# A change to a kernel

A Trainium2 kernel in raw Bass. Each change is traced through the code before it is run; then its result is given, and at the end why.

## The inputs

The reference program's inputs, by name, type and shape:

~~~text
x: float32 [3125, 256]
src: int32 [50000]
dst: int32 [50000]
L0_gnn_weight: float32 [256, 256]
L0_gnn_attn_l: float32 [4, 64]
L0_gnn_attn_r: float32 [4, 64]
L0_ffn_attention_mask: float32 [8, 1, 1, 128]
L0_ffn_wr: float32 [256, 1]
L0_ffn_br: float32 [1]
L0_ffn_w1: float32 [256, 1024]
L0_ffn_b1: float32 [1024]
L0_ffn_w2: float32 [1024, 256]
L0_ffn_b2: float32 [256]
L1_gnn_W: float32 [256, 256]
L1_gnn_b: float32 [256]
L1_ffn_W_fx: float32 [256, 512]
L1_ffn_b_fx: float32 [512]
L1_ffn_W_x: float32 [256, 512]
L1_ffn_b_x: float32 [512]
L1_ffn_W_slice: float32 [64, 64]
L1_ffn_b_slice: float32 [64]
L1_ffn_W_q: float32 [64, 64]
L1_ffn_W_k: float32 [64, 64]
L1_ffn_W_v: float32 [64, 64]
L1_ffn_W_out: float32 [512, 256]
L1_ffn_b_out: float32 [256]
L1_ffn_temperature: float32 [1, 8, 1, 1]
L2_gnn_W: float32 [256, 256]
L2_gnn_b: float32 [256]
L2_ffn_router_w: float32 [8, 256]
L2_ffn_w1: float32 [8, 256, 256]
L2_ffn_b1: float32 [8, 256]
L2_ffn_w2: float32 [8, 256, 256]
L2_ffn_b2: float32 [8, 256]
L3_gnn_W: float32 [256, 8, 32]
L3_gnn_att_src: float32 [8, 32]
L3_gnn_att_dst: float32 [8, 32]
L3_gnn_bias: float32 [256]
L3_ffn_Wr: float32 [256, 8]
L3_ffn_br: float32 [8]
L3_ffn_W1: float32 [8, 256, 512]
L3_ffn_b1: float32 [8, 512]
L3_ffn_W2: float32 [8, 512, 256]
L3_ffn_b2: float32 [8, 256]
L3_ffn_gamma: float32 [256]
L3_ffn_beta: float32 [256]
~~~

## The kernel

This version passes the check below. Parts that the changes do not touch are left out, as marked.

~~~python
import concourse.bass as bass
from concourse import mybir
from contextlib import ExitStack
F32 = mybir.dt.float32
I32 = mybir.dt.int32
BF16 = mybir.dt.bfloat16
ALU = mybir.AluOpType
ACT = mybir.ActivationFunctionType
AX = mybir.AxisListType
ds = bass.ds
P = 128
D = 256
# ... lines 13 to 15 left out
NT = (N_NODES + P - 1) // P
REST = N_NODES - (NT - 1) * P
CH = 5
NC = NT // CH
CW = CH * P
HALF = CW // 2
ROW = 264
W3 = 3 * D
ET = 392
# ... lines 25 to 35 left out
BIG_NUM = 3.0e38
GROUPS = SLOTS // GRP
# ... lines 38 to 48 stand in the diff
    j = sum(g >= d for d in DONE_AT) - 1
    return j, g - DONE_AT[j] if j >= 0 else -1
# ... lines 51 to 64 left out
class Chain:
    def __init__(self, sem):
        self.sem, self.done, self.turn = sem, 0, 0
    def mark(self, ins):
        ins.then_inc(self.sem, 1)
        self.done += 1
    def sync(self, eng):
        eng.wait_ge(self.sem, self.turn + self.done)
    def step(self, eng, ins):
        self.mark(ins)
        self.sync(eng)
    def enter(self, i, per):
        self.turn, self.first = i * per, self.done
    def leave(self, n, per):
        assert self.done - self.first == per, (self.done - self.first, per)
        self.done, self.turn = self.first + n * per, 0
def build(nc, a, out):
    ctx = ExitStack()
    with ctx:
        def sb(name, shape, dt=F32):
            return ctx.enter_context(nc.sbuf_tensor(name, shape, dt))
        sems = {}
        def sem(name):
            if name not in sems:
                sems[name] = ctx.enter_context(nc.semaphore(name))
            return sems[name]
        X = sb("X", [P, NT * D])
        ACC = sb("ACC", [P, NT * ROW])
# ... lines 93 to 95 left out
        WA = sb("WA", [P, 4096])
        WB = sb("WB", [P, 4096])
        WG = sb("WG", [P, KB * 272])
        SW = sb("SW", [P, CH * 512])
        OH = sb("OH", [P, 2 * GRP * P])
        SRCI = sb("SRCI", [P, SLOTS + GRP * NG], I32)
        DREL = sb("DREL", [P, SLOTS + GRP * NG])
        WROW = sb("WROW", [1, 512], I32)
# ... lines 104 to 111 stand in the diff
        ST6 = sb("ST6", [P, NT * 6])
        MEAN = sb("MEAN", [P, NT])
        VAR = sb("VAR", [P, NT])
# ... lines 115 to 119 left out
        DINV = sb("DINV", [P, NT])
        DEG = sb("DEG", [P, NT])
# ... lines 122 to 127 stand in the diff
        CSTB = sb("CSTB", [P, 13 * D])
        B1 = sb("B1", [P, 16])
        PB = [ctx.enter_context(nc.psum_tensor(f"PB{i}", [P, 512], F32)) for i in range(8)]
        HT2 = sb("HT2", [P, 4 * CW])
# ... lines 132 to 138 left out
        SPLIT = BIG[:, 0:NT * W3 // 2].bitcast(BF16)
        REST1 = SW[:, 0:2 * D]
# ... lines 141 to 157 stand in the diff
        slot_dstf = SW[:, 1536:2048]
        ADS = SMALL[:, 0:4 * NT]
        SEL16, SELGE, HCNT = SMALL[:, 400:416], SMALL[:, 420:420 + 2 * NT], SMALL[:, 475:475 + NT]
        SCORE = SMALL[:, 500:500 + NT]
        ST10 = SMALL[:, 600:600 + 12 * CH]
        def pairs(c, k):
            at = 680 + c % 2 * 60 + k * 2 * CH
# ... lines 165 to 193 left out
        line = Chain(sem("dve_line"))
# ... lines 195 to 208 left out
        def _(sp):
            with nc.allow_non_contiguous_dma(reason="edge index columns"):
                sp.dma_start(IDN[:, 0:NT], a["dst"][0:NT * P].rearrange("(t p) -> p t", p=P)).then_inc(sem("ld_idn"), 16)
            sp.dma_start(dst2, a["dst"].rearrange("(p c) -> p c", p=P)).then_inc(sem("ld_dst"), 16)
            wg = WG[:, :].rearrange("p (b c) -> p b c", b=KB)
            sp.dma_start(wg[:, :, 0:D], a["L0_gnn_weight"].rearrange("(b p) c -> p b c", p=P)).then_inc(sem("ld_w0"), 16)
            sp.dma_start(CSTB[:, 0:D], a["L0_gnn_attn_l"].rearrange("h d -> (h d)").partition_broadcast(P)).then_inc(sem("ld_w0"), 16)
            sp.dma_start(CSTB[:, D:2 * D], a["L0_gnn_attn_r"].rearrange("h d -> (h d)").partition_broadcast(P)).then_inc(sem("ld_w0"), 16)
# ... lines 217 to 220 left out
            def store_table(st):
                for c in range(NC):
                    sp.wait_ge(sem("rows"), rows_before(st) + AHEAD + (c + 1) * CH)
                    sp.dma_start(table[c * CW:(c + 1) * CW, :].rearrange("(t p) c -> p t c", p=P),
                                 ACC[:, c * CH * ROW:(c + 1) * CH * ROW].rearrange("p (t c) -> p t c", c=ROW)).then_inc(sem("table_stored"), 16)
# ... lines 226 to 232 left out
            sp.dma_start(WA[:, 0:KB * 1024].rearrange("p (b c) -> p b c", b=KB), a["L0_ffn_w1"].rearrange("(b p) c -> p b c", p=P)).then_inc(sem("ld_f0"), 16)
            sp.dma_start(WB[:, 0:8 * D].rearrange("p (b c) -> p b c", b=8), a["L0_ffn_w2"].rearrange("(b p) c -> p b c", p=P)).then_inc(sem("ld_f0"), 16)
            with nc.allow_non_contiguous_dma(reason="bias columns"):
                sp.dma_start(B1[:, 0:8], a["L0_ffn_b1"].rearrange("(b p) -> p b", p=P)).then_inc(sem("ld_f0"), 16)
            sp.dma_start(CSTB[:, 2 * D:3 * D], a["L0_ffn_b2"].partition_broadcast(P)).then_inc(sem("ld_f0"), 16)
            sp.dma_start(CSTB[:, 3 * D:4 * D], a["L0_ffn_wr"].rearrange("a b -> (a b)").partition_broadcast(P)).then_inc(sem("ld_f0"), 16)
            sp.dma_start(SLF[:, 15:16], a["L0_ffn_br"].partition_broadcast(P)).then_inc(sem("ld_f0"), 16)
            for n, name in ((4, "L1_gnn_b"), (5, "L2_gnn_b"), (6, "L3_gnn_bias"), (7, "L3_ffn_gamma"), (8, "L3_ffn_beta")):
                sp.dma_start(CSTB[:, n * D:(n + 1) * D], a[name].partition_broadcast(P)).then_inc(sem("ld_bias"), 16)
# ... lines 242 to 244 left out
            sp.dma_start(WA[:, 1024:2048].rearrange("p (b c) -> p b c", b=KB), a["L1_ffn_W_fx"].rearrange("(b p) c -> p b c", p=P)).then_inc(sem("ld_t1"), 16)
            sp.dma_start(WA[0:64, 2048:4096].rearrange("p (h c) -> p h c", h=8), a["L1_ffn_W_xT"].rearrange("(h p) c -> p h c", p=64)).then_inc(sem("ld_t1"), 16)
            for n, name in enumerate(("W_slice", "W_q", "W_k", "W_v")):
                sp.dma_start(WB[0:64, 64 * n:64 * n + 64], a["L1_ffn_" + name]).then_inc(sem("ld_t1"), 16)
            sp.dma_start(WB[0:64, 256:2304].rearrange("p (h c) -> p h c", h=8), a["L1_ffn_W_out"].rearrange("(h p) c -> p h c", p=64)).then_inc(sem("ld_t1"), 16)
# ... lines 250 to 260 left out
            for j in range(NC):
                for t in range(CH):
                    sp.wait_ge(sem(f"t1_sws{t}"), 16 * (j + 1))
                sp.dma_start(SWT[:, j * CH * 512:(j + 1) * CH * 512].rearrange("p (t c) -> p t c", c=512),
                             swtab[j * CW:(j + 1) * CW, :].rearrange("(t p) c -> p t c", p=P)).then_inc(sem("t1_swl"), 16)
# ... lines 266 to 271 left out
            sp.dma_start(WA[:, :].rearrange("p (e b c) -> p e b c", e=8, b=KB), a["L2_ffn_w1"].rearrange("e (b p) c -> p e b c", p=P)).then_inc(sem("ld_m2"), 16)
            sp.dma_start(WB[:, :].rearrange("p (e b c) -> p e b c", e=8, b=KB), a["L2_ffn_w2"].rearrange("e (b p) c -> p e b c", p=P)).then_inc(sem("ld_m2"), 16)
# ... lines 274 to 281 left out
            sp.dma_start(CSTB[:, 0:D], a["L3_gnn_att_src"].rearrange("h d -> (h d)").partition_broadcast(P)).then_inc(sem("ld_wg"), 16)
            sp.dma_start(CSTB[:, D:2 * D], a["L3_gnn_att_dst"].rearrange("h d -> (h d)").partition_broadcast(P)).then_inc(sem("ld_wg"), 16)
# ... lines 284 to 294 left out
            for k in range(2):
                sp.dma_start(WB[:, k * 1024:(k + 1) * 1024].rearrange("p (b c) -> p b c", b=4),
                             one("L3_ffn_W2", k).rearrange("e (b p) c -> p (e b) c", p=P)).then_inc(sem("ld_f3b"), 16)
                sp.dma_start(CSTB[:, k * D:(k + 1) * D], one("L3_ffn_b2", k).rearrange("e c -> (e c)").partition_broadcast(P)).then_inc(sem("ld_f3b"), 16)
# ... lines 299 to 306 left out
        def _(g):
            g.iota(IOTA[:, :], pattern=[[1, P]], base=0, channel_multiplier=0, allow_small_or_imprecise_dtypes=True).then_inc(sem("cst"), 1)
            g.iota(IOTAP[:, :], pattern=[[P, 4]], base=0, channel_multiplier=1, allow_small_or_imprecise_dtypes=True).then_inc(sem("cst"), 1)
            g.memset(ONES[:, :], 1.0).then_inc(sem("cst"), 1)
            g.wait_ge(sem("cst"), 3)
            g.affine_select(out=IDENT[:, :], in_=ONES[:, :], compare_op=ALU.is_equal, fill=0.0, base=0,
                            pattern=[[-1, P]], channel_multiplier=1).then_inc(sem("cst"), 1)
            g.affine_select(out=EARLIER[:, :], in_=ONES[:, :], compare_op=ALU.is_gt, fill=0.0, base=0,
# ... lines 315 to 325 stand in the diff
                                     in_offset=bass.IndirectOffsetOnAxis(ap=SLI[:, k:k + 1], axis=0)).then_inc(sem("ld_slots"), 16)
                g.indirect_dma_start(out=slot_dst[:, k * P:(k + 1) * P], out_offset=None, in_=a["dst"].rearrange("(t e) -> t e", e=P),
                                     in_offset=bass.IndirectOffsetOnAxis(ap=SLI[:, k:k + 1], axis=0)).then_inc(sem("ld_slots"), 16)
            def gather_slots(tb, st, ring, width, rows):
                if st == "a1":
                    g.wait_ge(sem("slots_ready"), 1)
                g.wait_ge(sem("table_stored"), (GNNS.index(tb) + 1) * NC * 16)
                for n in range(SLOTS):
# ... lines 334 to 337 left out
                    g.indirect_dma_start(out=ring[:, k * width:(k + 1) * width], out_offset=None, in_=rows,
                                         in_offset=bass.IndirectOffsetOnAxis(ap=SRCI[:, n:n + 1], axis=0)).then_inc(sem(f"slot_in{q}"), 16)
# ... lines 340 to 342 left out
            with g.Fori(0, NC) as c:
                g.wait_ge(sem("a3_out"), c + 1)
                acc = ACC[:, ds(c * CH * ROW, CH * ROW)].rearrange("p (t c) -> p t c", c=ROW)[:, :, 0:D]
                g.tensor_tensor(acc, acc, CSTB[:, 6 * D:7 * D].unsqueeze(1).to_broadcast([P, CH, D]), ALU.add).then_inc(sem("a3_biased"), 1)
# ... lines 347 to 353 stand in the diff
                pe.wait_ge(sem("xt"), tiles_before(st) + AHEAD + n + 1 - (1 if j == 0 else banks))
                for b in range(KB):
                    mm = pe.transpose(PB[bank + j % banks][:, b * P:(b + 1) * P], XS[:, j * D + b * P:j * D + (b + 1) * P], IDENT[:, :])
                mm.then_inc(sem("tp"), 1)
            def project(st, width):
                pe.sem_inc(sem(f"{st}_mm"), AHEAD)
                def body(c, more):
                    for j in range(CH):
                        at = ahead(c, j, 2, more)
# ... lines 363 to 367 left out
                        for b in range(KB):
                            mm = pe.matmul(PB[2 + j][:, 0:width], XT[:, b * CW + j * P:b * CW + (j + 1) * P],
                                           WG[:, b * GW:b * GW + width], start=(b == 0), stop=(b == KB - 1))
                        mm.then_inc(sem(f"{st}_mm"), 1)
# ... lines 372 to 390 stand in the diff
                    pe.wait_ge(sem("g0_xt"), t)
                for k, buf in ((0, FROM_COL), (1, FROM_ROW)):
                    for b in range(KB):
                        mm = pe.transpose(PB[k][:, b * P:(b + 1) * P], buf[:, t * D + b * P:t * D + (b + 1) * P], IDENT[:, :])
# ... lines 395 to 415 left out
            def ffn(st, w1, w2, ready1, ready2):
                pe.sem_inc(sem(f"{st}_hid"), AHEAD)
                def body(c, more):
                    pe.wait_ge(sem("xt"), tiles_before(st) + AHEAD + c * CH + CH)
                    pe.wait_ge(*ready1)
                    for h in range(8):
                        n = c * 8 + h
                        pe.wait_ge(sem(f"{st}_act"), AHEAD + n + 1 - 2)
# ... lines 424 to 431 left out
                    pe.wait_ge(sem(f"{st}_act"), AHEAD + c * 8 + 8)
                    pe.wait_ge(*ready2)
                    for j in range(CH):
                        n = c * CH + j
                        pe.wait_ge(sem(f"{st}_out"), AHEAD + n + 1 - (1 if j == 0 else 2))
# ... lines 437 to 443 left out
            def select(k):
# ... lines 445 to 447 left out
                else:
                    pe.matmul(PB[6][:, 0:NT], EARLIER[:, :], SELGE[:, NT:2 * NT], start=True, stop=True)
                    mm = pe.matmul(PB[6][:, 64:64 + 2 * NT], ONES[:, :], SELGE, start=True, stop=True)
                mm.then_inc(sem("sel_whole"), 1)
            def chosen_ffn(st):
                def hidden(c, h):
# ... lines 454 to 485 stand in the diff
                                pe.transpose(PB[0][:, k * P:(k + 1) * P], slot_srcf[:, k * P:(k + 1) * P], IDENT[:, :])
                                pe.transpose(PB[7][:, k * P:(k + 1) * P], slot_dstf[:, k * P:(k + 1) * P], IDENT[:, :])
                                mm = pe.matmul(PB[6][0:1, k * P:(k + 1) * P], SLF[:, 4 + k:5 + k], IDENT[:, :], start=True, stop=True)
# ... lines 489 to 512 stand in the diff
                wide = n < DONE_AT[0] * GRP
# ... lines 514 to 518 left out
                for k in range(n, n + 2):
                    r, h = k % BODY, k // GRP % 2 * GRP + k % GRP
                    to = bank[:, k % 2 * D:(k % 2 + 1) * D]
                    if st == "a1":
                        mm = pe.matmul(to, OH[:, h * P:(h + 1) * P], G[:, r * ROW:r * ROW + D], start=True, stop=True)
                    else:
                        for part in range(3):
# ... lines 526 to 531 stand in the diff
                pe.wait_ge(sem("rows"), rows_before("g1") + AHEAD + NT)
                for b in range(KB):
# ... lines 534 to 540 left out
                pe.sem_inc(sem("a1_mm"), BODY)
                pe.sem_inc(sem(f"{st}_tok"), AHEAD)
# ... lines 543 to 584 left out
                pe.matmul(PB[1][0:64, :], ONES[0:1, 0:64], RN, start=True, stop=True).then_inc(sem(f"{st}_tokens"), 1)
# ... lines 586 to 609 left out
                for n in range(NT):
                    if n > 1:
                        pe.wait_ge(sem(f"{st}_out"), n - 1)
# ... lines 613 to 619 left out
            def sums_and_experts():
                pe.sem_inc(sem("a2_mm"), BODY)
# ... lines 622 to 763 left out
            ffn("f3", WA, WB, (sem("ld_f3a"), 16 * 4), (sem("f3_weights"), 1))
        @block.scalar
        def _(act):
            with nc.allow_non_contiguous_dma(reason="edge index columns"):
                act.dma_start(IDN[:, NT:2 * NT], a["src"][0:NT * P].rearrange("(t p) -> p t", p=P)).then_inc(sem("ld_idn"), 16)
            act.sem_inc(sem("xt"), AHEAD)
# ... lines 770 to 772 left out
            def to_xt(st, c, j, bank=0, banks=2):
                act.wait_ge(sem("tp"), tiles_before(st) + AHEAD + c * CH + j + 1)
                act.activation(XT[:, :].rearrange("p (b n) -> p b n", b=KB)[:, :, j * P:(j + 1) * P],
                               PB[bank + j % banks][:, 0:D].rearrange("p (b n) -> p b n", b=KB), ACT.Copy).then_inc(sem("xt"), 1)
# ... lines 777 to 792 left out
            def ffn(st, func, root=None):
                act.sem_inc(sem(f"{st}_act"), AHEAD)
                def body(c, more, first=False):
                    for h in range(8):
# ... lines 797 to 800 left out
                        ins.then_inc(sem(f"{st}_act"), 1)
# ... lines 802 to 815 left out
            def root(st, c):
                act.wait_ge(sem("chunk_var"), ROOT_AT[st, c])
                if st == "g0":
                    to, what = pairs(c, 1), pairs(c, 0)
                else:
                    to, what = T1[:, c * CH:(c + 1) * CH], VAR[:, c * CH:(c + 1) * CH]
                act.activation(to, what, ACT.Sqrt).then_inc(sem("chunk_std"), 1)
            def applied(t):
# ... lines 824 to 826 left out
                for k, buf in ((0, FROM_COL), (1, FROM_ROW)):
                    at = k * CH + j
# ... lines 829 to 849 left out
            for c in range(NC):
                act.wait_ge(sem("g0_logit"), c + 1)
                at = ADS[:, c * CH * 4:(c + 1) * CH * 4]
                act.activation(at, at, ACT.Exp).then_inc(sem("g0_exp"), 1)
                if c + 1 < NC:
                    g0_chunk(c + 1)
                root("f0", c)
# ... lines 857 to 863 stand in the diff
                    k = 2 + 2 * (h % 2)
                    for s in range(2):
                        ins = act.activation(HT[:, h * CW + s * HALF:h * CW + (s + 1) * HALF], PB[k + s][:, 0:HALF], ACT.Gelu_apprx_tanh, bias=B1[:, h:h + 1])
                    ins.then_inc(sem(f"{st}_act"), 1)
# ... lines 868 to 907 left out
            def parts_of(st, n):
                act.wait_ge(sem("rows"), rows_before(st) + AHEAD + n + 1)
                act.activation(SPLIT[:, n * W3:n * W3 + D], tile(ACC, n, D, ROW), ACT.Copy).then_inc(sem(f"{st}_hi"), 1)
# ... lines 911 to 931 left out
            act.sem_inc(sem(f"{st}_z"), 1)
# ... lines 933 to 936 left out
            def exps(g, r):
                act.wait_ge(sem(f"{st}_z"), g + 2)
                act.activation(G[:, r * GRP * ROW:(r + 1) * GRP * ROW].rearrange("p (k c) -> p k c", c=ROW)[:, :, D:D + 8],
                               TMP[:, (r % 2) * 64:(r % 2 + 1) * 64].rearrange("p (k h) -> p k h", k=GRP), ACT.Exp).then_inc(sem(f"{st}_exp"), 1)
# ... lines 941 to 963 left out
        @block.vector
        def _(v):
# ... lines 966 to 995 stand in the diff
            def chunk(buf, c, w=D, stride=D):
                return buf[:, ds(c * CH * stride, CH * stride)].rearrange("p (t c) -> p t c", c=stride)[:, :, 0:w]
# ... lines 998 to 1013 left out
            def ln_apply(st, c, j, keep):
                t = c * CH + j
                v.wait_ge(sem("tp"), tiles_before(st) + AHEAD + t + 1 - CH)
                v.tensor_scalar(XS[:, j * D:(j + 1) * D], tile(X, t), MEAN[:, ds(t, 1)], RSTD[:, ds(t, 1)],
                                ALU.subtract, ALU.mult).then_inc(sem("xs"), 1)
                if keep:
                    line.mark(v.tensor_scalar(tile(X, t), tile(X, t), ONEP[:, ds(t, 1)], NMR[:, ds(t, 1)], ALU.mult, ALU.add))
            def attention_columns(dst, left, right, w, done):
# ... lines 1022 to 1025 left out
                v.sem_inc(sem(done), 1)
            def project(st, width, scaled):
                def body(c, more):
                    for j in range(CH):
                        at = ahead(c, j, 3, more)
# ... lines 1031 to 1040 left out
                        ins.then_inc(sem("rows"), 1)
                for j in range(3):
# ... lines 1043 to 1049 stand in the diff
                line.mark(v.tensor_tensor(mean, s6[:, 1, :], s6[:, 4, :], ALU.add))
                line.step(v, v.tensor_tensor(sq, s6[:, 2, :], s6[:, 5, :], ALU.add))
# ... lines 1052 to 1078 left out
            def head_logits(c):
# ... lines 1080 to 1089 left out
                v.tensor_tensor(al3, al3, top.unsqueeze(2).to_broadcast([P, CH, 4]), ALU.subtract).then_inc(sem("g0_logit"), 1)
# ... lines 1091 to 1098 left out
            def head_means(c):
                for j in range(CH):
                    t = c * CH + j
                    v.tensor_tensor(XS[:, j * D:(j + 1) * D].rearrange("p (h d) -> p h d", h=4), PB[2 + j][:, 0:D].rearrange("p (h d) -> p h d", h=4),
                                    ADS[:, t * 4:t * 4 + 4].unsqueeze(2).to_broadcast([P, 4, 64]), ALU.mult).then_inc(sem("g0_out"), 1)
# ... lines 1104 to 1111 left out
            def scores(c):
                own_scale("f0", c)
                for j in range(CH):
                    t = c * CH + j
                    line.mark(v.scalar_tensor_tensor(OH[:, 1024:1024 + D], tile(X, t), MEAN[:, t:t + 1], CSTB[:, 3 * D:4 * D], ALU.subtract, ALU.mult,
                                                     accum_out=SCORE[:, t:t + 1]))
# ... lines 1118 to 1123 left out
            for c in range(NC):
# ... lines 1125 to 1128 left out
                if c + 1 < NC:
                    gathered_scale(c + 1)
# ... lines 1131 to 1138 stand in the diff
            line.step(v, v.tensor_tensor(COEF[:, :], SCORE, T2[:, :], ALU.add))
            INTS, HI, LO, NEG = SMALL[:, 820:845].bitcast(I32), SMALL[:, 850:875], SMALL[:, 880:905], SMALL[:, 910:935]
            TURN, SURE = SMALL[:, 940:965], SMALL[:, 970:995]
# ... lines 1142 to 1151 left out
            line.step(v, v.tensor_scalar(SURE, LO, -2.0, 65535.0, ALU.mult, ALU.add))
            line.mark(v.tensor_tensor(TURN, TURN, NEG, ALU.mult))
            line.step(v, v.tensor_tensor(SURE, SURE, NEG, ALU.mult))
# ... lines 1155 to 1161 stand in the diff
                if k == 4:
                    line.mark(v.tensor_scalar(TURN, HI, FLOOR, 65536.0, ALU.is_gt, ALU.mult))
                    line.step(v, v.tensor_scalar(SURE, HI, FLOOR, -131072.0, ALU.is_lt, ALU.mult))
                    line.step(v, v.tensor_tensor(TURN, TURN, SURE, ALU.add))
                    line.mark(v.tensor_tensor(LO, LO, TURN, ALU.add))
                    line.step(v, v.memset(FLOOR, 0.0))
# ... lines 1168 to 1176 stand in the diff
                line.step(v, v.tensor_tensor(FLOOR, FLOOR, STEP, ALU.add))
            line.mark(v.tensor_scalar(SELGE[:, 0:NT], LO, FLOOR, None, ALU.is_gt))
            v.tensor_scalar(SELGE[:, NT:2 * NT], LO, FLOOR, None, ALU.is_equal).then_inc(sem("sel_part"), 1)
# ... lines 1180 to 1182 left out
            line.step(v, v.tensor_reduce(MET, PB[6][:, 64:64 + NT], AX.X, ALU.add))
            line.step(v, v.tensor_tensor_scan(SURE, TURN, TURN, 0.0, ALU.add, ALU.bypass))
            line.step(v, v.tensor_tensor(SURE, SURE, TURN, ALU.subtract))
            line.step(v, v.tensor_tensor(SURE, SURE, PB[6][:, 0:NT], ALU.add))
# ... lines 1187 to 1203 stand in the diff
                    v.tensor_copy(DREL[:, 0:SLOTS], PB[7][:, 0:SLOTS])
                    v.memset(SRCI[:, SLOTS:], 0)
                    v.memset(DREL[:, SLOTS:], -1.0)
                    v.tensor_copy(WROW[:, :], PB[6][0:1, 0:512]).then_inc(sem("slots_ready"), 1)
                    v.wait_ge(sem("slots_ready"), 1)
                    for j in range(3):
                        ln_apply("g1", 0, j, False)
# ... lines 1211 to 1237 stand in the diff
                    line.step(v, v.scalar_tensor_tensor(SMALL[:, 160:160 + NT - 1], IOTA[:, 0:NT - 1], 1.0, SMALL[:, 128:128 + NT - 1], ALU.add, ALU.add))
                    rank = SMALL[:, 160:160 + NT - 1].unsqueeze(1).to_broadcast([P, 4, NT - 1])
# ... lines 1240 to 1269 left out
                    line.step(v, v.tensor_tensor(le, rank, NAT.unsqueeze(2).to_broadcast([P, 4, NT - 1]), ALU.is_le))
                    line.step(v, v.tensor_reduce(SLF[:, 0:4], le, AX.X, ALU.add))
# ... lines 1272 to 1278 stand in the diff
                    line.mark(v.tensor_copy(slot_srcf, slot_src))
                    line.step(v, v.tensor_copy(slot_dstf, slot_dst))
# ... lines 1281 to 1287 stand in the diff
                    v.tensor_scalar(tile(ACC, t, D, ROW), PB[2 + t % CH][:, 0:D], DINV[:, t:t + 1], None, ALU.mult).then_inc(sem("rows"), 1)
                def rest(t):
                    v.wait_ge(sem("rows"), rows_before(st) + AHEAD + t + 1)
                    v.wait_ge(sem(f"{st}_hi"), t + 1)
                    v.tensor_tensor(REST1[:, (t % 2) * D:(t % 2 + 1) * D], tile(ACC, t, D, ROW), SPLIT[:, t * W3:t * W3 + D], ALU.subtract).then_inc(sem(f"{st}_rest"), 1)
                def low(t):
                    v.wait_ge(sem(f"{st}_rest"), t + 1)
                    v.wait_ge(sem(f"{st}_mid"), t + 1)
                    v.tensor_tensor(SPLIT[:, t * W3 + 2 * D:t * W3 + 3 * D], REST1[:, (t % 2) * D:(t % 2 + 1) * D], SPLIT[:, t * W3 + D:t * W3 + 2 * D],
                                    ALU.subtract).then_inc(sem(f"{st}_lo"), 1)
# ... lines 1298 to 1311 left out
            def onehot(st, g):
                oh = OH if st == "a1" else OHB
                v.wait_ge(sem(f"{st}_mm"), BODY + max(0, (g - 1) * GRP))
                v.tensor_tensor(oh[:, g % 2 * GRP * P:(g % 2 + 1) * GRP * P].rearrange("p (k n) -> p k n", k=GRP),
                                IOTA[:, :].unsqueeze(1).to_broadcast([P, GRP, P]),
                                DREL[:, g * GRP:(g + 1) * GRP].unsqueeze(2).to_broadcast([P, GRP, P]), ALU.is_equal).then_inc(sem(f"{st}_oh"), 1)
            def add_pair(st, n):
                bank = PB[n // 2 % (8 if n < DONE_AT[0] * GRP else 2)]
                v.wait_ge(sem(f"{st}_mm"), BODY + n + 2)
                for k in range(n, n + 2):
                    row = v.snap(slot_rows[k % GRP], min_val=0, max_val=(NT - 1) * ROW)
                    v.wait_ge(sem(f"{st}_acc"), BODY + k)
                    dst = ACC[:, ds(row, D)]
                    v.tensor_tensor(dst, dst, bank[:, k % 2 * D:(k % 2 + 1) * D], ALU.add).then_inc(sem(f"{st}_acc"), 1)
# ... lines 1326 to 1352 left out
            def gcn_table(st, bias):
# ... lines 1354 to 1357 left out
                else:
                    for t in range(NT):
# ... lines 1360 to 1364 left out
                        v.tensor_scalar(tile(ACC, t, D, ROW), PB[2 + t % CH][:, 0:D], DINV[:, t:t + 1], None, ALU.mult).then_inc(sem("rows"), 1)
# ... lines 1366 to 1391 left out
            v.sem_inc(sem("bn"), NT)
# ... lines 1393 to 1695 left out
            def body(i, end):
                for q in range(NG):
# ... lines 1698 to 1703 left out
                    for k in range(GRP):
# ... lines 1705 to 1713 left out
                        dst = ACC[:, ds(row, ROW)]
# ... lines 1715 to 1863 left out
~~~

## The check

Each version is built for the chip and then run in the instruction-level simulator with its race detector on. The run must end, and the outputs must be finite and agree with the reference within bounds. A version can fail by a data race, a semaphore race, a deadlock, NaN or inf, wrong values, a read of memory that it has not written, or a refusal by the build. The simulator fills memory that was never written with NaN and refuses most reads of bytes that still belong to an earlier tile.

## Change 1, to the kernel above

~~~diff
--- before.py
+++ after.py
@@ -38,11 +38,10 @@
 DONE_AT = tuple(-(-(SLOTS * (j + 1) // NC) // GRP) for j in range(NC))
 UNITS = 9 * CH
 AHEAD = 5
-H_EARLY = 6
-H_HALVES = 56
-H_AT_HIDDEN = (1, 2, 2, 0, 0)
-H_AT_OUTPUT = (1, 1, 0, 0, 0)
-H_LAST = 2
+D_RING = 16
+D_AT_STEP = 1
+D_LAST = 1
+SPAN = ET * P // P
 def tiles_before(st):
     return NT * ORDER.index(st)
 def chunk_done(g):
@@ -104,8 +103,6 @@
         IDENT = sb("IDENT", [P, P])
         ONES = sb("ONES", [P, P])
         IOTA = sb("IOTA", [P, P])
-        IOTAB = sb("IOTAB", [P, P], BF16)
-        ZEROB = sb("ZEROB", [P, NT], BF16)
         IOTAP = sb("IOTAP", [P, 4])
         EARLIER = sb("EARLIER", [P, P])
         MASK = sb("MASK", [P, NT])
@@ -122,6 +119,9 @@
         SMALL = sb("SMALL", [P, 6 * 200])
         IDN = sb("IDN", [P, 2 * NT], I32)
         SLI = sb("SLI", [P, 4], I32)
+        DIDX = sb("DIDX", [P, NT], I32)
+        NODE = sb("NODE", [P, NT])
+        BYNODE = sb("BYNODE", [P, 2 * NT + 1])
         SLF = sb("SLF", [P, 16])
         TMP = sb("TMP", [P, 2 * ROW])
         COEF = sb("COEF", [P, NT])
@@ -141,17 +141,15 @@
         OHB = OH[:, 0:GRP * P].bitcast(BF16)
         FROM_ROW, FROM_COL = BIG[:, 0:NT * D], BIG[:, NT * D:2 * NT * D]
         XTR = HT2[:, 0:KB * CW]
-        def f0_bank(c, j):
-            return PB[((1, 6) if c + 1 < NC else (7, 6))[j % 2]]
+        def f0_bank(j):
+            return PB[(2, 3, 4, 1, 5)[j]]
         HT = BIG[:, 0:8 * CW]
         dst2 = SW[:, 0:ET].bitcast(I32)
-        dlo = SW[:, ET:2 * ET].bitcast(I32)
-        dhi = SW[:, 2 * ET:3 * ET].bitcast(I32)
-        dlob = SW[:, 3 * ET:3 * ET + ET // 2].bitcast(BF16)
-        dhib = SW[:, 4 * ET:4 * ET + ET // 2].bitcast(BF16)
-        HB = 7
-        ob = OH[:, 0:HB * P].bitcast(BF16)
-        oa = TMP[:, 0:HB * NT].bitcast(BF16)
+        HEADS = TMP[:, 0:P]
+        BELOW = OH[:, 0:NT * P // 2].bitcast(BF16)
+        WITHIN = TMP[:, 0:SPAN // 2].bitcast(BF16)
+        PREV, WRAP, LAST = WA[:, 2048:2048 + P], WA[:, 2048 + P:2048 + 2 * P], WA[:, 2048 + 2 * P:2048 + 3 * P]
+        drows = lambda t: ACC[:, t % D_RING * SPAN:(t % D_RING + 1) * SPAN].bitcast(I32)
         slot_src = SW[:, 0:512].bitcast(I32)
         slot_dst = SW[:, 512:1024].bitcast(I32)
         slot_srcf = SW[:, 1024:1536]
@@ -315,11 +313,21 @@
                             pattern=[[1, P]], channel_multiplier=-1).then_inc(sem("cst"), 1)
             g.affine_select(out=MASK[:, :], in_=ONES[:, 0:NT], compare_op=ALU.is_gt, fill=0.0, base=N_NODES,
                             pattern=[[-P, NT]], channel_multiplier=-1).then_inc(sem("cst"), 1)
+            g.iota(NODE[:, :], pattern=[[P, NT]], base=0, channel_multiplier=1, allow_small_or_imprecise_dtypes=True).then_inc(sem("cst"), 1)
+            for to, base, step in ((PREV, 1, -1), (WRAP, 1 - P, -1), (LAST, 1 - P, 0)):
+                g.affine_select(out=to, in_=ONES[:, :], compare_op=ALU.is_equal, fill=0.0, base=base,
+                                pattern=[[step, P]], channel_multiplier=1).then_inc(sem("cst"), 1)
             g.wait_ge(sem("ld_idn"), 32)
             for t in range(NT):
                 for buf, n in ((FROM_COL, t), (FROM_ROW, NT + t)):
                     g.indirect_dma_start(out=buf[:, t * D:(t + 1) * D], out_offset=None, in_=a["x"],
                                          in_offset=bass.IndirectOffsetOnAxis(ap=IDN[:, n:n + 1], axis=0)).then_inc(sem(f"g0_in{t // CH}"), 16)
+            g.wait_ge(sem("d_given"), 2)
+            for t in range(NT):
+                if t >= D_RING:
+                    g.wait_ge(sem("d_within"), t - D_RING + 1)
+                g.indirect_dma_start(out=drows(t), out_offset=None, in_=a["dst"].rearrange("(p c) -> p c", p=P),
+                                     in_offset=bass.IndirectOffsetOnAxis(ap=DIDX[:, t:t + 1], axis=0)).then_inc(sem(f"d_in{t % 4}"), 16)
             g.wait_ge(sem("slot_tile"), 1)
             for k in range(4):
                 g.indirect_dma_start(out=slot_src[:, k * P:(k + 1) * P], out_offset=None, in_=a["src"].rearrange("(t e) -> t e", e=P),
@@ -347,7 +355,7 @@
         @block.tensor
         def _(pe):
             pe.sem_inc(sem("tp"), AHEAD)
-            pe.wait_ge(sem("cst"), 6)
+            pe.wait_ge(sem("cst"), 10)
             def turn(st, c, j, bank=0, banks=2):
                 n = c * CH + j
                 pe.wait_ge(sem("xs"), tiles_before(st) + n + 1)
@@ -372,19 +380,8 @@
                 turn(st, 0, 0)
                 turn(st, 0, 1)
                 chunks(pe, body)
-            hist = PB[7][:, 0:NT]
-            def count(n):
-                r = n % 2
-                pe.wait_ge(sem("h_onehot"), n + 1)
-                for k in range(HB):
-                    mm = pe.matmul(hist, ob[:, (r * HB + k) * P:(r * HB + k + 1) * P], oa[:, (r * HB + k) * NT:(r * HB + k + 1) * NT],
-                                   start=False, stop=False, skip_group_check=True)
-                mm.then_inc(sem("h_used"), 1)
-            pe.wait_ge(sem("iotab"), 1)
-            pe.sem_inc(sem("h_used"), 2)
-            pe.matmul(hist, IOTAB[:, :], ZEROB[:, :], start=True, stop=False, skip_group_check=True)
-            for n in range(H_EARLY):
-                count(n)
+            pe.wait_ge(sem("d_given"), 1)
+            pe.matmul(PB[7][:, 0:P], HEADS, IDENT[:, :], start=True, stop=True).then_inc(sem("d_spread"), 1)
             def turn_pair(t):
                 pe.wait_ge(sem("g0_ap"), t + 1)
                 if t:
@@ -454,32 +451,32 @@
                     n = c * 8 + h
                     if n > 1:
                         pe.wait_ge(sem(f"{st}_act"), n - 1)
+                    if c and h < 2:
+                        pe.wait_ge(sem(f"{st}_out"), (c - 1) * CH + (2, CH)[h])
                     for s in range(2):
                         for b in range(KB):
                             mm = pe.matmul(PB[2 + 2 * (h % 2) + s][:, 0:HALF], WA[:, b * 1024 + h * P:b * 1024 + (h + 1) * P],
                                            XT[:, b * CW + s * HALF:b * CW + (s + 1) * HALF], start=(b == 0), stop=(b == KB - 1))
                     mm.then_inc(sem(f"{st}_hid"), 1)
                 def output(c, j):
-                    n = c * CH + j
-                    if n > 1:
-                        pe.wait_ge(sem(f"{st}_out"), n - (0 if j == 0 else 1))
                     for h in range(8):
-                        mm = pe.matmul(f0_bank(c, j)[:, 0:D], HT[:, h * CW + j * P:h * CW + (j + 1) * P], WB[:, h * D:(h + 1) * D],
+                        mm = pe.matmul(f0_bank(j)[:, 0:D], HT[:, h * CW + j * P:h * CW + (j + 1) * P], WB[:, h * D:(h + 1) * D],
                                        start=(h == 0), stop=(h == 7))
                     mm.then_inc(sem(f"{st}_y"), 1)
                 for j in range(CH):
-                    turn(st, 0, j, 0, 1)
+                    turn(st, 0, j, 0, 2)
                 pe.wait_ge(sem("ld_f0"), 16 * 6)
-                done = H_EARLY
                 for c in range(NC):
                     pe.wait_ge(sem("xt"), tiles_before(st) + AHEAD + c * CH + CH)
                     for h in range(8):
                         hidden(c, h)
                         if c == 0:
                             select(h)
-                        for n in range(done, done + H_AT_HIDDEN[c]):
-                            count(n)
-                        done += H_AT_HIDDEN[c]
+                        if c == D_LAST + 1 and h == 0:
+                            pe.wait_ge(sem("d_given"), 3)
+                            pe.matmul(PB[7][:, 0:NT], PREV, BYNODE[:, 1:NT + 1], start=True, stop=False)
+                            pe.matmul(PB[7][:, 0:NT], WRAP, BYNODE[:, 0:NT], start=False, stop=True)
+                            pe.matmul(PB[7][:, 64:64 + NT], LAST, BYNODE[:, 1:NT + 1], start=True, stop=True).then_inc(sem("d_spread"), 1)
                         if c == NC - 1 and h == 2:
                             pe.wait_ge(sem("slot_rows"), 1)
                             for k in range(4):
@@ -489,24 +486,12 @@
                             mm.then_inc(sem("slotsT"), 1)
                     if c == 0:
                         select(8)
-                    if done == H_HALVES and c == H_LAST:
-                        pe.matmul(hist, IOTAB[:, :], ZEROB[:, :], start=False, stop=True, skip_group_check=True).then_inc(sem("hist"), 1)
-                    if c + 1 < NC:
-                        for j in range(CH):
+                    for j in range(CH):
+                        if c + 1 < NC:
                             turn(st, c + 1, j, 0, 1)
-                    pe.wait_ge(sem(f"{st}_act"), c * 8 + 8)
-                    if c == 0:
-                        pe.wait_ge(sem("sel_done"), 1)
-                    elif c == NC - 1:
-                        pe.wait_ge(sem("slots_ready"), 1)
-                    for j in range(CH):
+                        if j == 0:
+                            pe.wait_ge(sem(f"{st}_act"), c * 8 + 8)
                         output(c, j)
-                        for n in range(done, done + H_AT_OUTPUT[c]):
-                            count(n)
-                        done += H_AT_OUTPUT[c]
-                    if c == H_LAST:
-                        pe.wait_ge(sem("hist_sb"), 1)
-                        pe.matmul(hist, ONES[:, :], HCNT, start=True, stop=True).then_inc(sem("totals"), 1)
             chosen_ffn("f0")
             def pair(st, n):
                 q = n // GRP % NG
@@ -526,6 +511,8 @@
                             mm = pe.matmul(to, OHB[:, h * P:(h + 1) * P], GT[:, r * W3 + part * D:r * W3 + (part + 1) * D], start=(part == 0), stop=(part == 2))
                     mm.then_inc(sem(f"{st}_mm"), 1)
             pe.wait_ge(sem("ld_wg"), 16)
+            pe.wait_ge(sem("f0_out"), NT)
+            pe.wait_ge(sem("slots_ready"), 1)
             project("g1", D)
             def slices(st):
                 pe.wait_ge(sem("ld_t1"), 16 * 12)
@@ -857,7 +844,7 @@
             st = "f0"
             act.wait_ge(sem("g0_mm"), NT)
             for j in range(CH):
-                to_xt(st, 0, j, 0, 1)
+                to_xt(st, 0, j, 0, 2)
             for c in range(NC):
                 for h in range(8):
                     act.wait_ge(sem(f"{st}_hid"), c * 8 + h + 1)
@@ -966,30 +953,23 @@
             v.sem_inc(sem("rows"), AHEAD)
             v.sem_inc(sem("bn"), 2 * NT)
             v.memset(X[:, (NT - 1) * D:NT * D], 0.0).then_inc(sem("x_padded"), 1)
-            line.mark(v.memset(ZEROB[:, :], 0.0))
             line.mark(v.memset(ACC[:, :].rearrange("p (t c) -> p t c", c=ROW)[:, :, D:ROW], 0.0))
-            v.wait_ge(sem("cst"), 6)
-            line.sync(v)
-            v.tensor_copy(IOTAB[:, :], IOTA[:, :]).then_inc(sem("iotab"), 1)
+            line.mark(v.memset(BYNODE[:, 0:1], 0.0))
             v.wait_ge(sem("ld_dst"), 16)
-            line.mark(v.tensor_scalar(dlo, dst2, P - 1, None, ALU.bitwise_and))
-            line.step(v, v.tensor_scalar(dhi, dst2, 7, None, ALU.arith_shift_right))
-            line.mark(v.tensor_copy(dlob, dlo))
-            line.step(v, v.tensor_copy(dhib, dhi))
-            v.wait_ge(sem("iotab"), 1)
-            def count(n):
-                r = n % 2
-                v.wait_ge(sem("h_used"), n + 1)
-                at = n * HB
-                v.tensor_tensor(ob[:, r * HB * P:(r + 1) * HB * P].rearrange("p (k n) -> p k n", k=HB),
-                                IOTAB[:, :].unsqueeze(1).to_broadcast([P, HB, P]),
-                                dlob[:, at:at + HB].unsqueeze(2).to_broadcast([P, HB, P]), ALU.is_equal)
-                v.tensor_tensor(oa[:, r * HB * NT:(r + 1) * HB * NT].rearrange("p (k n) -> p k n", k=HB),
-                                IOTAB[:, 0:NT].unsqueeze(1).to_broadcast([P, HB, NT]),
-                                dhib[:, at:at + HB].unsqueeze(2).to_broadcast([P, HB, NT]),
-                                ALU.is_equal).then_inc(sem("h_onehot"), 1)
-            for n in range(H_EARLY):
-                count(n)
+            v.tensor_copy(HEADS, dst2[:, 0:1].to_broadcast([P, P])).then_inc(sem("d_given"), 1)
+            v.wait_ge(sem("cst"), 10)
+            v.wait_ge(sem("d_spread"), 1)
+            line.step(v, v.tensor_tensor(BELOW.rearrange("p (t n) -> p t n", t=NT), PB[7][:, 0:P].unsqueeze(1).to_broadcast([P, NT, P]),
+                                         NODE[:, :].unsqueeze(2).to_broadcast([P, NT, P]), ALU.is_le))
+            line.step(v, v.tensor_reduce(BYNODE[:, 1:NT + 1], BELOW.rearrange("p (t n) -> p t n", t=NT), AX.X, ALU.add))
+            line.step(v, v.tensor_scalar(BYNODE[:, 1:NT + 1], BYNODE[:, 1:NT + 1], -1.0, 0.0, ALU.add, ALU.max))
+            v.tensor_copy(DIDX[:, :], BYNODE[:, 1:NT + 1]).then_inc(sem("d_given"), 1)
+            def within(t):
+                v.wait_ge(sem(f"d_in{t % 4}"), 16 * (t // 4 + 1))
+                if t:
+                    v.wait_ge(sem("d_within"), t)
+                v.tensor_scalar(WITHIN, drows(t), NODE[:, t:t + 1], 0.0, ALU.is_le, ALU.add,
+                                accum_out=BYNODE[:, NT + 1 + t:NT + 2 + t]).then_inc(sem("d_within"), 1)
             def chunk_stats(c):
                 for j in range(CH):
                     v.bn_stats(tile(ST6, c * CH + j, 6, 6), tile(X, c * CH + j)).then_inc(sem("bn"), 1)
@@ -1043,7 +1023,6 @@
                     ln_apply(st, 0, j, False)
                 chunks(v, body)
             v.wait_ge(sem("ld_w0"), 16 * 3)
-            v.wait_ge(sem("h_used"), 2 + H_EARLY)
             attention_columns(lambda b, k: WG[:, b * GW + D + 4 - 4 * k:b * GW + D + 8 - 4 * k], CSTB[:, 0:D], CSTB[:, D:2 * D], 4, "g0_weights")
             def spread(s6, mean, dev, sq, var):
                 line.mark(v.tensor_tensor(dev, s6[:, 1, :], s6[:, 4, :], ALU.subtract))
@@ -1131,8 +1110,9 @@
                 head_means(c)
                 own_spread(c)
                 scores(c)
-            for j in range(CH):
-                ln_apply("f0", 0, j, True)
+            for c in range(2):
+                for j in range(CH):
+                    ln_apply("f0", c, j, True)
             line.step(v, v.tensor_tensor(SCORE, SCORE, RSTD[:, :], ALU.mult))
             line.mark(v.tensor_scalar(T2[:, :], MASK[:, :], BIG_NUM, -BIG_NUM, ALU.mult, ALU.add))
             line.step(v, v.tensor_scalar(SCORE, SCORE, SLF[:, 15:16], None, ALU.add))
@@ -1155,7 +1135,6 @@
             line.mark(v.tensor_tensor(HI, HI, TURN, ALU.add))
             line.mark(v.tensor_tensor(LO, LO, SURE, ALU.add))
             line.step(v, v.memset(FLOOR, -32768.0))
-            done = H_EARLY
             for k in range(8):
                 size = float(16 ** (3 - k % 4))
                 val = HI if k < 4 else LO
@@ -1168,9 +1147,8 @@
                 line.step(v, v.tensor_scalar(LIMIT, IOTA[:, 0:16], size, FLOOR, ALU.mult, ALU.add))
                 line.step(v, v.tensor_tensor(BEYOND, val.unsqueeze(1).to_broadcast([P, 16, NT]), LIMIT.unsqueeze(2).to_broadcast([P, 16, NT]), ALU.is_ge))
                 v.tensor_reduce(SEL16, BEYOND, AX.X, ALU.add).then_inc(sem("sel_part"), 1)
-                for n in range(done, done + H_AT_HIDDEN[0]):
-                    count(n)
-                done += H_AT_HIDDEN[0]
+                for t in range(k * D_AT_STEP, (k + 1) * D_AT_STEP):
+                    within(t)
                 v.wait_ge(sem("sel_whole"), k + 1)
                 line.step(v, v.tensor_scalar(ABOVE, PB[6][:, 0:16], float(KSEL), 0.0, ALU.is_ge, ALU.add, accum_out=MET))
                 line.step(v, v.tensor_scalar(STEP, MET, size, -size, ALU.mult, ALU.add))
@@ -1187,17 +1165,19 @@
             line.step(v, v.tensor_scalar(SURE, SURE, MET, float(KSEL), ALU.add, ALU.is_lt))
             line.step(v, v.tensor_tensor(SURE, SURE, SELGE[:, NT:2 * NT], ALU.mult))
             line.step(v, v.tensor_tensor(SURE, SURE, SELGE[:, 0:NT], ALU.add))
-            v.tensor_tensor(COEF[:, :], COEF[:, :], SURE, ALU.mult).then_inc(sem("sel_done"), 1)
-            v.wait_ge(sem("sel_done"), 1)
+            line.step(v, v.tensor_tensor(COEF[:, :], COEF[:, :], SURE, ALU.mult))
             for c in range(NC):
-                if c:
-                    for n in range(done, done + 8 * H_AT_HIDDEN[c]):
-                        count(n)
-                    done += 8 * H_AT_HIDDEN[c]
-                if c + 1 < NC:
+                if 0 < c < NC - 1:
                     for j in range(CH):
                         ln_apply("f0", c + 1, j, True)
-                else:
+                if c == D_LAST:
+                    for t in range(8 * D_AT_STEP, NT):
+                        within(t)
+                    v.wait_ge(sem("d_within"), NT)
+                    line.sync(v)
+                    v.scalar_tensor_tensor(BYNODE[:, 1:NT + 1], BYNODE[:, 1:NT + 1], float(SPAN), BYNODE[:, NT + 1:2 * NT + 1],
+                                           ALU.mult, ALU.add).then_inc(sem("d_given"), 1)
+                if c == NC - 1:
                     own_scale("g1", c - 1)
                     v.wait_ge(sem("slotsT"), 1)
                     v.tensor_copy(SRCI[:, 0:SLOTS], PB[0][:, 0:SLOTS])
@@ -1211,27 +1191,21 @@
                 for j in range(CH):
                     t = c * CH + j
                     v.wait_ge(sem("f0_y"), t + 1)
-                    v.tensor_tensor(OH[:, 1024 + (j % 2) * D:1024 + (j % 2 + 1) * D], f0_bank(c, j)[:, 0:D], CSTB[:, 2 * D:3 * D], ALU.add).then_inc(sem("f0_out"), 1)
+                    v.tensor_tensor(OH[:, 1024 + (j % 2) * D:1024 + (j % 2 + 1) * D], f0_bank(j)[:, 0:D], CSTB[:, 2 * D:3 * D], ALU.add).then_inc(sem("f0_out"), 1)
                     v.wait_ge(sem("f0_out"), t + 1)
                     line.step(v, v.scalar_tensor_tensor(tile(X, t), OH[:, 1024 + (j % 2) * D:1024 + (j % 2 + 1) * D], COEF[:, t:t + 1], tile(X, t), ALU.mult, ALU.add))
-                    for n in range(done, done + H_AT_OUTPUT[c]):
-                        count(n)
-                    done += H_AT_OUTPUT[c]
                 for j in range(CH):
                     line.mark(v.bn_stats(tile(ST6, c * CH + j, 6, 6), tile(X, c * CH + j)))
                 line.sync(v)
                 own_spread(c)
                 if c and c + 1 < NC:
                     own_scale("g1", c - 1)
-                if c == H_LAST:
-                    v.wait_ge(sem("hist"), 1)
-                    v.tensor_copy(HCNT, PB[7][:, 0:NT]).then_inc(sem("hist_sb"), 1)
-                    v.wait_ge(sem("hist_sb"), 1)
-                    line.step(v, v.tensor_scalar(DEG[:, :], HCNT, 1.0, None, ALU.add))
+                if c == D_LAST:
+                    v.wait_ge(sem("d_spread"), 2)
+                    line.step(v, v.tensor_tensor(DEG[:, :], BYNODE[:, 1:NT + 1], PB[7][:, 0:NT], ALU.subtract))
+                    line.step(v, v.tensor_scalar(DEG[:, :], DEG[:, :], 1.0, None, ALU.add))
                     v.reciprocal(DINV[:, :], DEG[:, :]).then_inc(sem("deg"), 1)
-                    v.wait_ge(sem("totals"), 1)
-                    line.step(v, v.tensor_copy(SMALL[:, 0:NT], PB[7][:, 0:NT]))
-                    line.step(v, v.tensor_tensor_scan(SMALL[:, 32:32 + NT], SMALL[:, 0:NT], SMALL[:, 0:NT], 0.0, ALU.add, ALU.bypass))
+                    line.step(v, v.tensor_copy(SMALL[:, 32:32 + NT], PB[7][:, 64:64 + NT]))
                     line.step(v, v.tensor_copy(SMALL[:, 64:64 + NT].bitcast(I32), SMALL[:, 32:32 + NT]))
                     line.step(v, v.tensor_scalar(SMALL[:, 96:96 + NT].bitcast(I32), SMALL[:, 64:64 + NT].bitcast(I32), 7, None, ALU.arith_shift_right))
                     line.step(v, v.tensor_copy(SMALL[:, 128:128 + NT], SMALL[:, 96:96 + NT].bitcast(I32)))
@@ -1272,7 +1246,7 @@
                     line.step(v, v.tensor_tensor(SLF[:, 8:12], NAT, SLF[:, 0:4], ALU.subtract))
                     line.step(v, v.tensor_scalar(SLF[:, 8:12], SLF[:, 8:12], float(ET - 1), None, ALU.min))
                     v.tensor_copy(SLI[:, :], SLF[:, 8:12]).then_inc(sem("slot_tile"), 1)
-                if c == H_LAST + 1:
+                if c == D_LAST + 1:
                     line.mark(v.tensor_scalar(SLF[:, 4:8], SLF[:, 0:4], float(ROW), None, ALU.mult))
                     line.step(v, v.tensor_scalar(SLF[:, 0:4], SLF[:, 0:4], float(P), None, ALU.mult))
                     v.wait_ge(sem("ld_slots"), 8 * 16)
@@ -1281,7 +1255,6 @@
                     for k in range(4):
                         ins = v.tensor_scalar(slot_dstf[:, k * P:(k + 1) * P], slot_dstf[:, k * P:(k + 1) * P], SLF[:, k:k + 1], None, ALU.subtract)
                     ins.then_inc(sem("slot_rows"), 1)
-            assert done == H_HALVES
             def project_parts(st):
                 def row(t):
                     v.wait_ge(sem(f"{st}_mm"), AHEAD + t + 1)
~~~

### Trace

1. The diff in order.
   - Constants: the H_* histogram counts go; D_RING=16, D_AT_STEP=1, D_LAST=1 and SPAN=392 come.
   - Buffers: IOTAB and ZEROB go; DIDX, NODE and BYNODE come. HEADS and WITHIN lie in TMP, BELOW in OH, PREV/WRAP/LAST in WA 2048:2432, `drows` in ACC.
   - `f0_bank(j)` becomes PB 2,3,4,1,5.
   - GpSimd: four more `cst` increments, then 25 row gathers with `d_in0..3` and `d_within`.
   - PE: `cst` 10, a HEADS spread into PB[7], new `f0_out` waits, the PREV/WRAP/LAST matmuls, interleaved turns and outputs, and waits before `project("g1")`.
   - ScalarE: first `to_xt` calls use two banks.
   - DVE: BELOW, BYNODE, `within`, chunk 1 normalised early, DEG from differences.

2. Sizes and operands. SMALL 820:845 gives NT=25, so CH=5 and NC=5. `drows` uses 16*392=6272 columns of ACC, which has 25*264=6600. BELOW needs 25*128/2=1600 fp32 columns of OH; GRP=8 (from `TMP[...]` split into 64 columns of k by 8) gives OH 2048. WITHIN needs 196 of TMP's 528. BYNODE reaches column NT+1+24=50 of 51. PREV ends at WA column 2432, above the f0 weights that end at 2048. TensorE operands are in SBUF, and GpSimd touches no PSUM.

3. Is the arithmetic right? `matmul(PB[7][:, 0:P], HEADS, IDENT)` gives out[m,n]=HEADS[n,m], the first dst of row n, in every partition. BELOW counts heads at or below node t*128+p; minus one and clamped at 0 it is a row index within 0..127. For sorted dst, row*392 plus the count in that row is the cumulative count. Clamping is right too: a head above the node makes the inner count 0. PREV has 1 where i=p+1, WRAP only at p=127, i=0 with columns 0:NT, LAST at p=127 for every i. Differences plus one give DEG; LAST gives the former running totals. WRAP column 0 reads `BYNODE[:, 0:1]`, which is memset. The LAST group's start clears written bits but not the first group's finished data. Values close.

4. `cst` count: three initial, IDENT 4, EARLIER 5, MASK 6, NODE 7, three selects 10. Both printed waits of 10 match.

5. ACC pads are memset before the gathers: the mark is covered by the first `line.step`, and GpSimd waits `d_given` 2 after it. The gathers then place small integers in some pads. Those bytes are written, and a1's matmul reads only `r * ROW:r * ROW + D`; no printed line uses the pads as zero. Lines 1240-1269 are left out.

6. Do the new banks collide? Output j=0 writes PB[2] after `f0_act` c*8+8, so ScalarE has finished h=6 and h=7. Hidden(1,0), on PB 2 and 3, waits `f0_out` 2; hidden(1,1), on PB 4 and 5, waits 5. Chunk 3 uses waits 12 and 15, chunk 4 uses 17 and 20. PB[1] is rewritten at output(c+1,3), after the h=1 wait. The initial turns alternate PB[0] and PB[1], and ScalarE reads with the same two banks. PB[6] is now left to select and the slots. PB[7] is rewritten after `d_given` 3, which DVE issues after reading HEADS there. These close.

7. Could the order deadlock? For c=1 DVE normalises chunk 2, finishes `within`, gives `d_given` 3, then consumes the outputs that PE issues in chunk 1. PE reaches c=2, h=0 with xs of chunk 2 ready and all 10 `f0_out`, so `d_spread` reaches 2. DVE then derives `slot_tile`; `slot_rows` comes in c=2, before PE needs it at c=4. Gather 16 waits `d_within` 1, which comes at select step 0; gather 24 waits 9, which is reached at D_LAST because 16 gathers are already out. `slotsT` precedes `slots_ready`, and PE waits for that only after the last outputs. No cycle appears.

8. Removed waits. `h_used` 2+H_EARLY guarded PE's reads of OH and TMP. HEADS now has `d_spread` 1 before BELOW, and BELOW has its `line.step` reduction before attention columns. WITHIN is rewritten only after `d_within` t. `sel_done` gave way to a `line.step`; COEF is used by DVE. These are ordered.

9. What do the gather semaphores count? GpSimd issues
   `.then_inc(sem(f"d_in{t % 4}"), 16)`
   and DVE waits
   `v.wait_ge(sem(f"d_in{t % 4}"), 16 * (t // 4 + 1))`.
   The only throttle is `if t >= D_RING: g.wait_ge(sem("d_within"), t - D_RING + 1)`. For t=0..15 nothing separates the gathers, so 0, 4, 8 and 12 are in flight together on `d_in0`. DVE's first wait is 16 on `d_in0`, yet up to 64 increments are already coming.

10. Does the GpSimd queue give an order that closes this? The Trainium skill's page on DMA bandwidth and descriptors says a DMA's 16 increments come from engines finishing independently. It also warns that two DMAs in flight sharing a semaphore can meet the earlier one's threshold with the later one's early completions, with stale data observed; it asks for one semaphore per in-flight slot. Issue from one queue is no completion guarantee for both DMAs. Here the in-flight slots are 16 and the semaphores 4.

11. Middle and last trips. For t=5 the wait is `d_in1` 32 while gathers 1, 5, 9 and 13 may all be adding. Gather 16 starts after `within(0)`, but 4, 8 and 12 need not have landed; `within(4)` waits 32 on `d_in0` while 16 can add as well. For t=24 the threshold is 112, the complete total of gathers 0,4,...,24, so that last wait alone is unambiguous. The printed loads in the passing code mostly wait for complete totals (`ld_w0` 48, `ld_f0` 96), and `t1_sws{t}` keeps one semaphore per slot. No line acts that way for `d_in`.

12. Forecast. The row arithmetic, bank rotation and dependency order hold on the printed lines. The partial waits on `d_in0..3` can be satisfied by different gathers, and every schedule has up to four outstanding per semaphore, so the detector should object there first, as a semaphore race; the unordered read of `drows` is its consequence. The doubt is whether the detector treats gathers of one queue as completing in order.

Verdict before the run: it fails with a semaphore race (chance of passing: 36 in 100).

### Result

The version failed with a semaphore race.

~~~text
SemaphoreRace: DVE (I-14074) waits for semaphore $143 d_in0 >= 16, which can be met by Pool (I-463) (incremented it to 16) and also by Pool (I-499) (incremented it to 64): on hardware the wait may pass after either.
~~~

## Trying a fix

Steps 9 to 11 found this fault: Pool (I-463), at 16, and Pool (I-499), at 64, fit gathers 0 and 12 on `d_in0`, among which DVE's wait for 16 cannot choose. A repair needs complete totals: 256 for gathers 0 to 15, 144 for 16 to 24, each on one semaphore.

~~~diff
--- before.py
+++ after.py
@@ -328,5 +328,5 @@
                     g.wait_ge(sem("d_within"), t - D_RING + 1)
                 g.indirect_dma_start(out=drows(t), out_offset=None, in_=a["dst"].rearrange("(p c) -> p c", p=P),
-                                     in_offset=bass.IndirectOffsetOnAxis(ap=DIDX[:, t:t + 1], axis=0)).then_inc(sem(f"d_in{t % 4}"), 16)
+                                     in_offset=bass.IndirectOffsetOnAxis(ap=DIDX[:, t:t + 1], axis=0)).then_inc(sem(f"d_in{t // D_RING}"), 16)
             g.wait_ge(sem("slot_tile"), 1)
             for k in range(4):
@@ -966,5 +966,5 @@
             v.tensor_copy(DIDX[:, :], BYNODE[:, 1:NT + 1]).then_inc(sem("d_given"), 1)
             def within(t):
-                v.wait_ge(sem(f"d_in{t % 4}"), 16 * (t // 4 + 1))
+                v.wait_ge(sem(f"d_in{t // D_RING}"), 16 * min(D_RING, NT - t // D_RING * D_RING))
                 if t:
                     v.wait_ge(sem("d_within"), t)
~~~

Each wait now asks for everything its semaphore will receive, so no increment is left over. `within(0)` needs gathers 0 to 15, none of which waits on `d_within`; `within(16)` needs gather 24, which waits only for `within(8)`, so no cycle arises. Two semaphores replace four. The remaining risk is a second fault in the reused banks or in buffers whose other users are left out, since the race stopped the run early. Chance of passing: 77 in 100.

The patched version passed the check.

The pass confirms that complete totals on `d_in0` and `d_in1` remove the race, in the simulator; the patched version was not run on a chip. It cures the fault. It gives up some overlap: `within(0)` now holds select step 0 until all of gathers 0 to 15 have landed, where one semaphore per slot would ask for a single gather. The words "A repair needs complete totals" above are too strict as far as the order goes: one semaphore per slot would also make each wait unambiguous, since gather t + 16 is issued only after the wait in `within(t)`. The bank hunks passed only together with the rest, so none is proven alone.

## Why change 1 failed

The rule is in the Trainium skill's page on DMA bandwidth and descriptors: a DMA's 16 increments come from engines that finish independently, so where several DMAs in flight share a semaphore, a count that the first one could reach alone does not prove that its data landed. For DMAs such as these gathers, an increment left out of the count is safe only if it is ordered after the wait or after the increments that the wait counted. The unthrottled gathers had neither order.

Before the change the degree count used no ring: the histogram was built from `dst2`, filled by one DMA and awaited with `ld_dst` at its whole total of 16.

A chip would be exposed too: `within(0)` could count rows that have not landed and give a wrong DEG. The page reports stale data from such sharing on trn2; this kernel on a chip is not run.

The trace in hindsight. The forecast was right, and steps 9 and 10 decided it.

Step 7 is false in "with xs of chunk 2 ready and all 10 `f0_out`": before h=0 of c=2, PE waits for (2-1)*5+2=7; the 10 is asked at h=1. The absence of a cycle stands.

Step 11 is false in "that last wait alone is unambiguous": the waits at t=21, 22 and 23 ask for 96, which is also the complete total of the six gathers on each of `d_in1`, `d_in2` and `d_in3`. The earlier waits stay ambiguous, so the forecast does not change.

Step 2 names the wrong buffer: PREV ends at WA column 2176, and it is LAST that ends at 2432. All three still lie above the f0 weights.

Step 5 rested on left-out lines: the printed `dst = ACC[:, ds(row, ROW)]` spans the pads, and its use is not shown. The patched version writes the same pads and passed the simulator.

The result settles step 12's doubt: gathers of one Pool queue are not taken as completing in order.

To carry over. When a change adds a ring of DMAs, count how many can be in flight on each semaphore before the first wait, and check that each threshold needs every increment then outstanding, or that each one left out is ordered after the wait or after the increments that the wait counted.
